# A change to a kernel

A Trainium2 kernel in raw Bass. Each change is traced through the code before it is run; then its result is given, and at the end why.

## The inputs

From the reference program:

~~~python
kernel_name = 'mk_decoder_postln_d1_seqx_r8_78e86b'
~~~

The reference program's inputs, by name, type and shape:

~~~text
x: float32 [16, 56, 256]
ctx_2048: float32 [16, 1500, 256]
mask_BxSxS2_ff0: float32 [16, 56, 1500]
L0_attn_Wq: float32 [256, 256]
L0_attn_bq: float32 [256]
L0_attn_Wk: float32 [256, 256]
L0_attn_bk: float32 [256]
L0_attn_Wv: float32 [256, 256]
L0_attn_bv: float32 [256]
L0_attn_Wo: float32 [256, 256]
L0_attn_bo: float32 [256]
L0_xattn_wq: float32 [256, 256]
L0_xattn_bq: float32 [256]
L0_xattn_wk: float32 [256, 256]
L0_xattn_bk: float32 [256]
L0_xattn_wv: float32 [256, 256]
L0_xattn_bv: float32 [256]
L0_xattn_wo: float32 [256, 256]
L0_xattn_bo: float32 [256]
L0_ffn_gate_w: float32 [8, 256]
L0_ffn_W: float32 [256, 256]
L0_ffn_atoms: float32 [64, 2048]
L0_ffn_expert_atom_weights: float32 [8, 64]
L0_ffn_importance: float32 [8, 2048]
L0_ffn_mask_idx: int32 [2048]
~~~

## The kernel

This version passes the check below. Parts that the changes do not touch are left out, as marked.

~~~python
import concourse.bass as bass
from concourse import mybir
from contextlib import ExitStack
F32 = mybir.dt.float32
F32R = mybir.dt.float32r
BF16 = mybir.dt.bfloat16
I32 = mybir.dt.int32
U32 = mybir.dt.uint32
ALU = mybir.AluOpType
ACT = mybir.ActivationFunctionType
AX = mybir.AxisListType
B, S, D = 16, 56, 256
H, DH = 16, 16
L = 1500
P = 128
KT = D // P
T = B * S
TT = 2 * S
NT = T // TT
HALF = T // 2
HT = HALF // TT
LT = 125
LC = 500
NC = L // LC
TC = LC // LT
NL = L // LT
NP = H // 2
PD = 2 * DH
PN = 2 * S
GP = P // PD
SCALE = DH ** -0.5
QMAX = 127.0
QEPS = 1e-8
LN_EPS = 1e-5
ROUND = 1.5 * 2.0 ** 23
BIG = 3.0e38
def split(ap, n):
    return ap.rearrange("p (a b) -> p a b", a=n)
def self_attention_phase(nc, io, keep):
    ctx = ExitStack()
    with ctx:
        sb = lambda n, s, d=F32: ctx.enter_context(nc.sbuf_tensor(n, s, d))
        sem = lambda n: ctx.enter_context(nc.semaphore(n))
        WK, WV, WQ, WO, XK, XV, XQ = range(7)
# ... lines 45 to 61 left out
        def tokens_in(buf):
            return buf[0:TT].rearrange("p u n c -> p (u n c)")[:, 0:NT * D].rearrange("p (i d) -> p i d", i=NT)
# ... lines 64 to 89 left out
        ps = ctx.enter_context(nc.psum_tensor("psA", [P, 8, 512], F32))
# ... lines 91 to 142 left out
        def column(ap):
            return ap.rearrange("(k p) -> p k", k=KT)
        def row(ap, n):
            return ap.unsqueeze(0).broadcast_to([n, D])
        with nc.Block() as block:
# ... lines 148 to 195 left out
                def weight_transpose(k):
                    pe.wait_ge(w_in[k], 16)
                    if k >= 2:
                        pe.wait_ge(wT_act, k - 1)
                    if k >= 6:
                        pe.wait_ge(wT_lo, k - 5)
                    for m in range(KT):
                        for e in range(KT):
                            last = nc.tensor.transpose(ps[:, 6 + k % 2, m * D + e * P:m * D + (e + 1) * P],
                                                       w_raw[:, k, e, m * P:(m + 1) * P], keep["ident"][:])
                    last.then_inc(wT_in_psum, 1)
# ... lines 207 to 294 left out
                def weight_out(k):
                    act.wait_ge(wT_in_psum, k + 1)
                    src = ps[:, 6 + k % 2]
                    if k < XK:
                        dst = wT[:, k]
                    else:
                        dst = keep["wkT_hi" if k == XK else "wvT_hi"][:]
                    nc.scalar.activation(dst, split(src, KT), ACT.Copy).then_inc(wT_act, 1)
# ... lines 303 to 331 left out
            def _(dve):
# ... lines 333 to 363 left out
                def weight_lo(k):
                    dve.wait_ge(wT_act, k + 1)
                    hi = keep["wkT_hi" if k == XK else "wvT_hi"]
                    lo = keep["wkT_lo" if k == XK else "wvT_lo"]
                    nc.vector.tensor_tensor(lo[:], split(ps[:, 6 + k % 2], KT), hi[:].bitcast(F32), ALU.subtract).then_inc(wT_lo, 1)
# ... lines 369 to 400 left out
                for h in range(2):
# ... lines 402 to 410 left out
                    dve.wait_ge(x_steps, 4 * h + 2)
                    nc.vector.reciprocal(x_inv[:, g], x_scale[:, g]).then_inc(x_steps, 1)
                    dve.wait_ge(x_steps, 4 * h + 3)
                    for i in range(h * HT, (h + 1) * HT):
# ... lines 415 to 420 left out
                    nc.vector.tensor_scalar(x_intT[:, :, h * HALF:(h + 1) * HALF], split(psb[:, 4 + h, 0:KT * HALF], KT),
                                            -QMAX, None, ALU.max).then_inc(x_intT_ready, 1)
                dve.wait_ge(row_ready, 1)
                for i in range(NT):
# ... lines 425 to 428 left out
                for h in range(2):
                    g = slice(h * HT, (h + 1) * HT)
                    dve.wait_ge(q_scaled_ready, (h + 1) * HT)
                    nc.vector.tensor_tensor(query[:, g], q_scaled[:, g], xbq_row[:].unsqueeze(1).broadcast_to([TT, HT, D]), ALU.add).then_inc(query_ready, HT)
                dve.wait_ge(mask_ready, 1)
                for n in range(4):
# ... lines 435 to 438 left out
                    for e in range(2):
                        nc.vector.tensor_scalar(qbd[:, m, bs, e], src, head_mask[:, e:e + 1], None, ALU.mult).then_inc(qbd_ready, 1)
                for n in range(4):
                    m, h = n % 2, n // 2
# ... lines 443 to 445 left out
UNITS = [
# ... lines 447 to 449 left out
    ([("K", 0, 1)], [("K", 0, 2)]),
    ([("V", 1, 0)], [("V", 2, 0)]),
    ([("V", 3, 0)], [("V", 4, 0)]),
    ([("K", 1, 0)], [("K", 1, 1)]),
    ([("K", 1, 2)], [("V", 5, 0)]),
]
RESULT_AFTER = {0: 0, 2: 1, 4: 2, 6: 3}
UNITS_R = [(before, after + ([("R", RESULT_AFTER[t], 0)] if t in RESULT_AFTER else [])) for t, (before, after) in enumerate(UNITS)]
def ordered(units):
    return {u: n for n, u in enumerate(u for before, after in units for u in before + after)}
AT, AT_R = ordered(UNITS), ordered(UNITS_R)
ORDER = list(AT)
NU, NR = len(AT), len(RESULT_AFTER)
NU2 = 2 * NU + NR
AT_LAST = {("R", k, 0): k for k in range(NR)}
HI = [u for u in ORDER if u[0] != "V"]
HI_AT = {u: n for n, u in enumerate(HI)}
NHI = len(HI)
R_STEPS = 11
def units_before(half, a):
    if isinstance(half, int) and half == 0:
        return NU * (1 + a)
    return half * NU2 + NU - NR + a * (NU + NR)
PREPARE_AT = {3: 1, 7: 2, 10: 3, 12: 4, 14: 5, 16: 6}
TB = 3
E, A_ATOMS, NS = 8, 64, 2048
EST = 3
STACK = 3
def cross_attention_phase(nc, io, keep):
    ctx = ExitStack()
    with ctx:
        sb = lambda n, s, d=F32: ctx.enter_context(nc.sbuf_tensor(n, s, d))
        sem = lambda n: ctx.enter_context(nc.semaphore(n))
# ... lines 483 to 511 left out
        room = v_sb[:, 1].rearrange("p l d -> p (l d)")
        wo_raw, w_raw, wo_tmp = (split(room[:, n * KT * D:(n + 1) * KT * D], KT) for n in range(3))
        diag = split(room[:, 3 * KT * D:3 * KT * D + KT * P], KT)
        wo_int = split(room[:, 4 * KT * D:4 * KT * D + KT * D // 2].bitcast(BF16), KT)
        ones = room[:, 5 * KT * D:5 * KT * D + TT]
        bo_row = room[0:TT, 5 * KT * D + TT:5 * KT * D + TT + D]
        gate = probsT[0:E].rearrange("p h j n -> p (h j n)")[:, 0:NS]
        atoms = scores[0:A_ATOMS].rearrange("p h l -> p (h l)")[:, 0:NS]
        w8_lo = k_stack[0:E, NP - 2:NP].rearrange("p k l -> p (k l)")[:, 0:NS]
        wo_scale = sb("wo_scale", [P, KT])
        wo_inv = sb("wo_inv", [P, KT])
        gate_raw = sb("gate_raw", [E, D])
        atom_w = sb("atom_w", [E, A_ATOMS])
# ... lines 525 to 530 left out
        ps_scores = ctx.enter_context(nc.psum_tensor("ps_scores", [P, NC, 512], F32))
        ps_T = ctx.enter_context(nc.psum_tensor("ps_T", [P, 2, 512], F32))
        ps_proj = ctx.enter_context(nc.psum_tensor("ps_proj", [P, 2, 512], F32))
        psb_proj, psb_scores = ps_proj[:, :, :].bitcast(BF16), ps_scores[:, :, :].bitcast(BF16)
        ps_out = ctx.enter_context(nc.psum_tensor("ps_out", [P, 512], F32))
# ... lines 536 to 541 left out
        unit_out = sem("unit_out")
# ... lines 543 to 556 left out
        load = {n: sem(f"in_{n}") for n in ("wo", "w", "gate", "atom_w", "atoms", "imp", "bo", "bv")}
# ... lines 558 to 561 left out
        W_T, GATE_T, WO_T, SCALE_ROW, ATOM_T, DELTAS = range(1, 7)
        prepared_in_psum = sem("prepared_in_psum")
        prepared_out = sem("prepared_out")
        wT_lo_ready = sem("wfT_lo_ready")
        atom_steps = sem("atom_steps")
        atom_exp = sem("atom_exp")
        gate_exp = sem("gate_exp")
        gate_steps = sem("gate_steps")
        w8_hi_ready = sem("w8_hi_ready")
        w8_lo_ready = sem("w8_lo_ready")
        w_stacked = sem("w_stacked")
        x1_bo_ready = sem("x1_bo_ready")
        def q_rows(src, b):
            return src[:, :, b].rearrange("m (k r) n -> r (m k) n", r=PD)
        with nc.Block() as block:
            @block.sync
            def _(sp):
                def load_chunk(b, c):
                    sp.dma_start(context[:, c * TC:(c + 1) * TC],
                                 io["ctx"][b, c * LC:(c + 1) * LC].rearrange("(j p) d -> p j d", p=LT)).then_inc(ctx_in[c], 16)
                def load_mask(b, a):
                    for e in range(2):
                        sp.dma_start(mask_sb[e * S:(e + 1) * S, a], io["mask"][b]).then_inc(mask_in[a], 16)
                def load_q(b, a):
                    for g, src in enumerate(("q_hi", "q_lo", "q_hi")):
                        sp.dma_start(q_stack[g * PD:(g + 1) * PD, a].bitcast(F32), q_rows(io[src], b)).then_inc(q_in[a], 16)
                def load_weights():
                    rows = lambda w: w.rearrange("(k p) d -> p k d", p=P)
                    row = lambda v: v.unsqueeze(0).broadcast_to([TT, D])
                    sp.dma_start(wo_raw, rows(io["L0_xattn_wo"])).then_inc(load["wo"], 16)
                    sp.dma_start(w_raw, rows(io["L0_ffn_W"])).then_inc(load["w"], 16)
                    sp.dma_start(gate_raw[:], io["L0_ffn_gate_w"]).then_inc(load["gate"], 16)
                    sp.dma_start(atom_w[:], io["L0_ffn_expert_atom_weights"]).then_inc(load["atom_w"], 16)
                    sp.dma_start(gate, io["L0_ffn_importance"]).then_inc(load["imp"], 16)
                    sp.dma_start(atoms, io["L0_ffn_atoms"]).then_inc(load["atoms"], 16)
                    sp.dma_start(bo_row, row(io["L0_xattn_bo"])).then_inc(load["bo"], 16)
                    sp.dma_start(keep["bv_row"][:], row(io["L0_xattn_bv"])).then_inc(load["bv"], 16)
                def k_out(first, at, m):
                    return first + at[("K", m, NC - 1)] + 1 + 2
                def stack_k(m):
                    for k in range(GP):
                        rows = slice(k * PD, (k + 1) * PD)
                        for g, src in enumerate((k_hi, k_hi, k_lo)):
                            sp.dma_start(k_stack[g * PD:(g + 1) * PD, m * GP + k].bitcast(F32), src[rows].bitcast(F32)).then_inc(k_in[m * GP + k], 16)
                def batch(b, half, a, at, project, load):
                    if project:
                        first = units_before(half, a)
                        for c in range(NC):
                            if load:
                                sp.wait_ge(unit_in_psum, first + at[("X", c, 1)] + 1)
                                load_chunk(b + 2, c)
                        sp.wait_ge(unit_out, k_out(first, at, 0))
                        stack_k(0)
                        if load:
                            sp.wait_ge(scores_ready, (b + 1) * NP)
                            load_mask(b + 2, a)
                            load_q(b + 2, a)
                        sp.wait_ge(unit_out, k_out(first, at, 1))
                        stack_k(1)
                for c in range(NC):
                    load_chunk(0, c)
                load_weights()
                for a in range(2):
                    load_q(a, a)
                    load_mask(a, a)
                for c in range(NC):
                    sp.wait_ge(unit_in_psum, AT[("X", c, 1)] + 1)
                    load_chunk(1, c)
                sp.wait_ge(unit_out, k_out(0, AT, 0))
                stack_k(0)
                sp.wait_ge(w8_lo_ready, 1)
                w_stack = keep["w_stack"]
                sp.dma_start(w_stack[E:2 * E].bitcast(F32), w8_lo.bitcast(F32)).then_inc(w_stacked, 16)
                sp.dma_start(w_stack[2 * E:3 * E].bitcast(F32), w_stack[0:E].bitcast(F32)).then_inc(w_stacked, 16)
                sp.wait_ge(w_stacked, 32)
                sp.wait_ge(unit_out, k_out(0, AT, 1))
                stack_k(1)
                for a in range(2):
# ... lines 640 to 645 left out
            def _(pool):
                nc.gpsimd.memset(minus_half[:], -0.5).then_inc(half_set, 1)
                pool.wait_ge(half_set, 1)
                for i in range(NT):
                    pool.wait_ge(var_ready, i + 1)
                    nc.gpsimd.tensor_tensor(rstd[:, i:i + 1], var_eps[:, i:i + 1], minus_half[:, i:i + 1], ALU.pow).then_inc(rstd_ready, 1)
            @block.tensor
            def _(pe):
                def terms(w_hi, w_lo, x_hi, x_lo):
                    return ((w_hi, x_hi), (w_hi, x_lo), (w_lo, x_hi))
                def result(first, at, k):
# ... lines 657 to 662 left out
                    elif k == 1:
                        pe.wait_ge(unit_out, first + at[("R", 0, 0)] + 1 + 2)
                        for e in range(2):
                            dst = ps_proj[0:TT, bank, 0:D].rearrange("p (k e d) -> p k e d", k=NP, e=2)[:, :, e]
# ... lines 667 to 673 left out
                    else:
                        pe.wait_ge(unit_out, first + at[("R", 2, 0)] + 1 + 2)
                        for m in range(KT):
                            last = nc.tensor.matmul(ps_proj[0:TT, bank, 0:D], r_intT[:, m], keep["wo_intT"][:, m], start=m == 0, stop=m == KT - 1)
# ... lines 678 to 708 left out
                def scores_of(b, half, a, t, before):
                    if t == 0:
                        pe.wait_ge(q_in[a], 16 * STACK * (half + 1))
                    pe.wait_ge(k_in[t], 16 * STACK * (b + 1))
                    if before:
                        pe.wait_ge(scores_ready, b * NP + t)
                    for c in range(NC):
                        last = nc.tensor.matmul(ps_scores[0:PN, c, 0:LC], q_stack[:, a, t], k_stack[:, t, c * LC:(c + 1) * LC],
                                                start=True, stop=True)
                        if c == 0 and not before:
                            last.then_inc(values_done, 2)
                    last.then_inc(scores_in_psum, 1)
                def transposes(b, t, k):
                    if k == 0:
                        pe.wait_ge(probs_ready, b * NP + t + 1)
                    if k < 2:
                        pe.wait_ge(probsT_act, 2 * (b * NP + t) + k + 1)
                    else:
                        pe.wait_ge(probsT_dve, b * NP + t + 1)
                    for j in range(TC):
                        last = nc.tensor.transpose(ps_T[0:LT, (TB * t + k) % 2, j * PN:(j + 1) * PN],
                                                   scores[:, t % 2, (k * TC + j) * LT:(k * TC + j + 1) * LT], keep["ident"][0:PN, 0:PN])
                    last.then_inc(probsT_in_psum, 1)
# ... lines 732 to 747 left out
                def batch(b, half, a, slots, at):
                    project = bool(at)
                    for t in range(NP):
                        transposes(b, t, 0)
                        transposes(b, t, 1)
                        if t + 2 < NP:
                            scores_of(b, half, a, t + 2, True)
                        elif project:
                            scores_of(b + 1, half + a, 1 - a, t + 2 - NP, True)
                        transposes(b, t, 2)
                        before, after = slots[t]
                        for u in before:
                            unit(units_before(half, a), at, half if u[0] == "R" else b + 1, u, 1 - a)
                        values(b, half, a, t, range(0, 2 * TC))
                        for u in after:
                            unit(units_before(half, a), at, half if u[0] == "R" else b + 1, u, 1 - a)
                        values(b, half, a, t, range(2 * TC, NL))
                def prepare(n):
                    if n == 1:
                        pe.wait_ge(load["w"], 16)
                        for m in range(KT):
                            for e in range(KT):
                                last = nc.tensor.transpose(ps_scores[:, 0, m * D + e * P:m * D + (e + 1) * P], w_raw[:, e, m * P:(m + 1) * P], keep["ident"][:])
                        last.then_inc(prepared_in_psum, 1)
                        pe.wait_ge(load["gate"], 16)
                        for m in range(KT):
                            last = nc.tensor.transpose(ps_out[:, m * E:(m + 1) * E], gate_raw[:, m * P:(m + 1) * P], keep["ident"][0:E, 0:E])
                        last.then_inc(prepared_in_psum, 1)
                    if n == 2:
                        pe.wait_ge(wo_int_ready, 1)
                        for m in range(KT):
                            for e in range(KT):
                                last = nc.tensor.transpose(psb_scores[:, 1, m * D + e * P:m * D + (e + 1) * P], wo_int[:, e, m * P:(m + 1) * P], keep["ident_b"][:])
                        last.then_inc(prepared_in_psum, 1)
                        pe.wait_ge(ones_set, 1)
                        pe.wait_ge(diag_ready, KT)
                        for e in range(KT):
                            last = nc.tensor.matmul(ps_scores[0:TT, 2, e * P:(e + 1) * P], ones, diag[:, e], start=True, stop=True)
                        last.then_inc(prepared_in_psum, 1)
                    if n == 3:
                        pe.wait_ge(atom_steps, 3)
                        pe.wait_ge(prepared_out, GATE_T)
                        nc.tensor.transpose(ps_out[0:A_ATOMS, 0:E], atom_pn[:], keep["ident"][0:E, 0:E]).then_inc(prepared_in_psum, 1)
                    if n == 4:
                        pe.wait_ge(prepared_out, ATOM_T)
                        pe.wait_ge(wT_lo_ready, 1)
                        pe.wait_ge(load["atoms"], 16)
                        for c in range(NS // 512):
                            dst = ps_scores[0:E, c] if c < NC else ps_T[0:E, 0]
                            last = nc.tensor.matmul(dst, atom_pT[:], atoms[:, c * 512:(c + 1) * 512], start=True, stop=True)
                        last.then_inc(prepared_in_psum, 1)
# ... lines 799 to 815 left out
            def _(act):
                def unit_hi(first, at, n, u):
                    kind, p, q = u
                    if kind in "VR":
                        return
                    act.wait_ge(unit_in_psum, first + at[u] + 1)
                    src = ps_proj[:, at[u] % 2, 0:LC]
                    if kind == "X":
                        nc.scalar.activation(cT_hi[:, q, p * LC:(p + 1) * LC], src, ACT.Copy).then_inc(hi_ready, 1)
                    else:
                        if q == 0:
                            for k in range(GP):
                                done = n * 16 * STACK if p == 0 else (n + 1) * 16 * STACK
                                other = (1 - p) * GP + k
                                if p == 1 or not isinstance(n, int) or n > 0:
                                    act.wait_ge(k_in[other], done)
                        nc.scalar.activation(k_hi[:, q * LC:(q + 1) * LC], src, ACT.Identity,
                                             bias=keep["xbk"][:, p:p + 1]).then_inc(hi_ready, 1)
                def exponentials(b, t):
                    act.wait_ge(scores_ready, b * NP + t + 1)
                    nc.scalar.activation(scores[:, t % 2], scores[:, t % 2], ACT.Exp, scale=-1.0, bias=shift[:, t % 2:t % 2 + 1],
                                         accum_out=keep["sums"][:, b, t:t + 1]).then_inc(probs_ready, 1)
                def batch(b, half, a, slots, at):
                    project = bool(at)
                    for t in range(NP):
                        act.wait_ge(values_done, b * NP + t + 1)
                        for k in (1, 2):
                            act.wait_ge(probsT_in_psum, TB * (b * NP + t) + k + 1)
                            nc.scalar.activation(probsT[:, t % 2, k * TC:(k + 1) * TC],
                                                 ps_T[0:LT, (TB * t + k) % 2, 0:TC * PN].rearrange("p (j n) -> p j n", j=TC),
                                                 ACT.Copy).then_inc(probsT_act, 1)
                        for u in slots[t][0] + slots[t][1]:
                            unit_hi(units_before(half, a), at, b + 1, u)
                        if t + 2 < NP:
                            exponentials(b, t + 2)
                        elif project:
                            exponentials(b + 1, t + 2 - NP)
                    act.wait_ge(values_done, (b + 1) * NP + 2)
                    nc.scalar.activation(keep["outT"][:, a], ps_out[:, 0:2 * PN], ACT.Copy).then_inc(out_copied, 1)
                nc.scalar.activation(keep["credit"][:, 1:2], keep["ident"][:, 0:1], ACT.Copy).then_inc(probsT_act, 2)
                nc.scalar.activation(keep["credit"][:, 2:3], keep["ident"][:, 0:1], ACT.Copy).then_inc(out_copied, 1)
                def prepare(n):
                    if n == 1:
                        act.wait_ge(prepared_in_psum, W_T)
                        nc.scalar.activation(keep["wT_hi"][:], split(ps_scores[:, 0], KT), ACT.Copy).then_inc(prepared_out, 1)
                        act.wait_ge(prepared_in_psum, GATE_T)
                        nc.scalar.activation(keep["gateT"][:], split(ps_out[:, 0:KT * E], KT), ACT.Copy).then_inc(prepared_out, 1)
                        act.wait_ge(atom_steps, 1)
                        nc.scalar.activation(atom_p[:], atom_w[:], ACT.Exp, bias=atom_shift[:, 0:1], accum_out=atom_sum[:, 0:1]).then_inc(atom_exp, 1)
                        act.wait_ge(load["imp"], 16)
                        nc.scalar.activation(gate, gate, ACT.Exp, scale=-1.0).then_inc(gate_exp, 1)
                    if n == 2:
                        act.wait_ge(prepared_in_psum, WO_T)
                        nc.scalar.activation(keep["wo_intT"][:], split(psb_scores[:, 1, 0:KT * D], KT), ACT.Copy).then_inc(prepared_out, 1)
                        act.wait_ge(prepared_in_psum, SCALE_ROW)
                        nc.scalar.activation(keep["wo_scale_row"][:], ps_scores[0:TT, 2, 0:D], ACT.Copy).then_inc(prepared_out, 1)
                    if n == 3:
                        act.wait_ge(prepared_in_psum, ATOM_T)
                        nc.scalar.activation(atom_pT[:], ps_out[0:A_ATOMS, 0:E], ACT.Copy).then_inc(prepared_out, 1)
                    if n == 5:
                        act.wait_ge(gate_steps, 4)
                        nc.scalar.activation(keep["w_stack"][0:E], gate, ACT.Copy).then_inc(w8_hi_ready, 1)
                for n, u in enumerate(ORDER):
                    unit_hi(0, AT, 0, u)
# ... lines 880 to 890 left out
            def _(dve):
                def result(first, at, tile, k):
# ... lines 893 to 895 left out
                    if k == 0:
                        nc.vector.reciprocal(rsum[:], keep["sums"][:, bass.ds(2 * tile, 2)]).then_inc(r_steps, 1)
                        dve.wait_ge(r_steps, done + 1)
                        nc.vector.tensor_tensor(r_norm[:], ps_proj[0:PN, bank].rearrange("p (k d) -> p k d", d=PD),
                                                rsum[:].rearrange("p b k -> p (b k)").unsqueeze(2).broadcast_to([PN, 2 * NP, PD]),
                                                ALU.mult).then_inc(unit_out, 1)
                    elif k == 1:
                        nc.vector.tensor_tensor(r_sb[:], ps_proj[0:TT, bank, 0:D], keep["bv_row"][:], ALU.add).then_inc(unit_out, 1)
                        dve.wait_ge(unit_out, first + at[("R", 1, 0)] + 1 + 2)
                        nc.vector.tensor_reduce(r_scale[:], r_sb[:], AX.X, ALU.max, apply_absolute_value=True).then_inc(r_steps, 1)
                        dve.wait_ge(r_steps, done + 2)
                        nc.vector.tensor_scalar(r_scale[:], r_scale[:], 1.0 / QMAX, QEPS, ALU.mult, ALU.max).then_inc(r_steps, 1)
                        dve.wait_ge(r_steps, done + 3)
                        nc.vector.reciprocal(r_inv[:], r_scale[:]).then_inc(r_steps, 1)
                        dve.wait_ge(r_steps, done + 4)
                        nc.vector.tensor_scalar(r_tmp[:], r_sb[:], r_inv[:, 0:1], ROUND, ALU.mult, ALU.add).then_inc(r_steps, 1)
# ... lines 912 to 915 left out
                    else:
                        nc.vector.scalar_tensor_tensor(out=r_tmp[:], in0=ps_proj[0:TT, bank, 0:D], scalar=r_scale[:, 0:1],
                                                       in1=keep["wo_scale_row"][:], op0=ALU.mult, op1=ALU.mult).then_inc(unit_out, 1)
                        dve.wait_ge(unit_out, first + at[("R", 3, 0)] + 1 + 2)
                        nc.vector.tensor_tensor(resid[:], r_tmp[:], x1[:, tile], ALU.add).then_inc(r_steps, 1)
                        dve.wait_ge(r_steps, done + 6)
                        nc.vector.bn_stats(stats[:], resid[:]).then_inc(r_steps, 1)
# ... lines 923 to 925 left out
                        dve.wait_ge(r_steps, done + 9)
                        nc.vector.tensor_scalar(var_eps[:, bass.ds(tile, 1)], mv[:, 1:2], LN_EPS, None, ALU.add).then_inc(var_ready, 1)
                def centre(tile):
                    dve.wait_ge(rstd_ready, tile + 1)
                    nc.vector.tensor_scalar(x2[:, tile], resid[:], mv[:, 0:1], rstd[:, bass.ds(tile, 1)], ALU.subtract, ALU.mult).then_inc(r_steps, 2)
                def unit_rest(first, at, n, u, a):
                    kind, p, q = u
                    bank = at[u] % 2
                    if kind == "R":
                        result(first, at, n, p)
                        return
                    if kind == "V":
                        dve.wait_ge(unit_in_psum, first + at[u] + 1)
                        nc.vector.tensor_copy(v_sb[0:LT, a, 2 * p:2 * p + 2], split(ps_proj[0:LT, bank], 2)).then_inc(unit_out, 1)
                        return
                    dve.wait_ge(hi_ready, n * NHI + HI_AT[u] + 1)
                    if kind == "X":
                        c = slice(p * LC, (p + 1) * LC)
                        nc.vector.tensor_tensor(cT_lo[:, q, c], ps_proj[:, bank, 0:LC], cT_hi[:, q, c].bitcast(F32),
                                                ALU.subtract).then_inc(unit_out, 1)
                    else:
                        c = slice(q * LC, (q + 1) * LC)
                        nc.vector.scalar_tensor_tensor(out=k_lo[:, c], in0=ps_proj[:, bank, 0:LC], scalar=keep["xbk"][:, p:p + 1],
                                                       in1=k_hi[:, c].bitcast(F32), op0=ALU.add, op1=ALU.subtract).then_inc(unit_out, 1)
                def masked_scores(b, half, a, t, before):
                    if t == 0:
                        dve.wait_ge(mask_in[a], 32 * (half + 1))
                    if before:
                        dve.wait_ge(probsT_in_psum, TB * (b * NP + t - 1))
                    if before:
                        dve.wait_ge(wait_taken, b * NP + t)
                    dve.wait_ge(scores_in_psum, b * NP + t + 1)
                    nc.vector.memset(wait_cell[:], 0.0).then_inc(wait_taken, 1)
                    nc.vector.tensor_tensor_reduce(out=split(scores[:, t % 2], NC), in0=ps_scores[0:PN, :, 0:LC],
                                                   in1=split(mask_sb[:, a], NC), scale=-1.0, scalar=BIG, op0=ALU.add, op1=ALU.min,
                                                   accum_out=shift[:, t % 2:t % 2 + 1]).then_inc(scores_ready, 1)
                def batch(b, half, a, slots, at):
                    project = bool(at)
                    for t in range(NP):
                        dve.wait_ge(values_done, b * NP + t + 1)
                        dve.wait_ge(probsT_in_psum, TB * (b * NP + t) + 1)
                        nc.vector.tensor_copy(probsT[:, t % 2, 0:TC],
                                              ps_T[0:LT, (TB * t) % 2, 0:TC * PN].rearrange("p (j n) -> p j n", j=TC)).then_inc(probsT_dve, 1)
                        if t + 2 < NP:
                            masked_scores(b, half, a, t + 2, True)
                        elif project:
                            masked_scores(b + 1, half + a, 1 - a, t + 2 - NP, True)
                        for u in slots[t][0] + slots[t][1]:
                            unit_rest(units_before(half, a), at, half - 1 if u[0] == "R" else b + 1, u, 1 - a)
                    if at is AT_R:
                        centre(half - 1)
                nc.vector.memset(keep["credit"][:, 0:1], 0.0).then_inc(unit_out, 2)
                def prepare(n):
                    if n == 1:
                        nc.vector.memset(ones, 1.0).then_inc(ones_set, 1)
                        dve.wait_ge(load["wo"], 16)
                        nc.vector.tensor_reduce(wo_scale[:], wo_raw, AX.X, ALU.max, apply_absolute_value=True).then_inc(wo_steps, 1)
                        dve.wait_ge(load["atom_w"], 16)
                        nc.vector.tensor_reduce(atom_shift[:], atom_w[:], AX.X, ALU.max, negate=True).then_inc(atom_steps, 1)
                        dve.wait_ge(wo_steps, 1)
                        nc.vector.tensor_scalar(wo_scale[:], wo_scale[:], 1.0 / QMAX, QEPS, ALU.mult, ALU.max).then_inc(wo_steps, 1)
                        dve.wait_ge(wo_steps, 2)
                        nc.vector.reciprocal(wo_inv[:], wo_scale[:]).then_inc(wo_steps, 1)
                        for e in range(KT):
                            nc.vector.tensor_scalar(diag[:, e], keep["ident"][:], wo_scale[:, e:e + 1], None, ALU.mult).then_inc(diag_ready, 1)
                        dve.wait_ge(wo_steps, 3)
                        for e in range(KT):
                            nc.vector.tensor_scalar(wo_tmp[:, e], wo_raw[:, e], wo_inv[:, e:e + 1], ROUND, ALU.mult, ALU.add).then_inc(wo_steps, 1)
                        dve.wait_ge(wo_steps, 5)
                        nc.vector.tensor_scalar(wo_tmp, wo_tmp, ROUND, QMAX, ALU.subtract, ALU.min).then_inc(wo_steps, 1)
                        dve.wait_ge(wo_steps, 6)
                        nc.vector.tensor_scalar(wo_int, wo_tmp, -QMAX, None, ALU.max).then_inc(wo_int_ready, 1)
                        dve.wait_ge(prepared_out, W_T)
                        nc.vector.tensor_tensor(keep["wT_lo"][:], split(ps_scores[:, 0], KT), keep["wT_hi"][:].bitcast(F32), ALU.subtract).then_inc(wT_lo_ready, 1)
                    if n == 2:
                        dve.wait_ge(atom_exp, 1)
                        nc.vector.reciprocal(atom_rsum[:], atom_sum[:]).then_inc(atom_steps, 1)
                        dve.wait_ge(atom_steps, 2)
                        nc.vector.tensor_scalar(atom_pn[:], atom_p[:], atom_rsum[:, 0:1], None, ALU.mult).then_inc(atom_steps, 1)
                        dve.wait_ge(gate_exp, 1)
                        nc.vector.tensor_scalar(gate, gate, 1.0, None, ALU.add).then_inc(gate_steps, 1)
                    if n == 3:
                        dve.wait_ge(gate_steps, 1)
                        nc.vector.reciprocal(gate, gate).then_inc(gate_steps, 1)
                        dve.wait_ge(load["bo"], 16)
                        nc.vector.tensor_tensor(x1[:], x1[:], bo_row.unsqueeze(1).broadcast_to([TT, NT, D]), ALU.add).then_inc(x1_bo_ready, 1)
                    if n == 5:
                        dve.wait_ge(prepared_in_psum, DELTAS)
                        dve.wait_ge(gate_steps, 2)
                        g = gate[:, 0:NC * 512].rearrange("p (a b) -> p a b", a=NC)
                        nc.vector.tensor_tensor(g, ps_scores[0:E, 0:NC], g, ALU.mult).then_inc(gate_steps, 1)
                        g = gate[:, NC * 512:NS]
                        nc.vector.tensor_tensor(g, ps_T[0:E, 0], g, ALU.mult).then_inc(gate_steps, 1)
                    if n == 6:
                        dve.wait_ge(w8_hi_ready, 1)
                        nc.vector.tensor_tensor(w8_lo, gate, keep["w_stack"][0:E].bitcast(F32), ALU.subtract).then_inc(w8_lo_ready, 1)
                for n, u in enumerate(ORDER):
                    unit_rest(0, AT, 0, u, 0)
                    prepare(PREPARE_AT.get(n, 0))
                dve.wait_ge(w8_lo_ready, 1)
                dve.wait_ge(x1_bo_ready, 1)
                dve.wait_ge(load["bv"], 16)
                masked_scores(0, 0, 0, 0, False)
                masked_scores(0, 0, 0, 1, False)
                for a in range(2):
                    batch(a, 0, a, UNITS, AT)
                with dve.Fori(1, B // 2 - 1) as i:
                    batch(2 * i, i, 0, UNITS_R, AT_R)
                    batch(2 * i + 1, i, 1, UNITS, AT)
                batch(B - 2, B // 2 - 1, 0, UNITS_R, AT_R)
                batch(B - 1, B // 2 - 1, 1, [([], [])] * NP, {})
                for k in range(NR):
                    unit_rest(units_before(B // 2 - 1, 1), AT_LAST, NT - 1, ("R", k, 0), 0)
                centre(NT - 1)
def kept(nc, ctx):
    sb = lambda n, s, d=F32: ctx.enter_context(nc.sbuf_tensor(n, s, d))
    return {
# ... lines 1043 to 1053 left out
        "credit": sb("credit", [P, 4]),
# ... lines 1055 to 1062 left out
NST = NS // P
CLIP = 50.0
def feed_forward_phase(nc, io, keep):
    ctx = ExitStack()
    with ctx:
        sb = lambda n, s, d=F32: ctx.enter_context(nc.sbuf_tensor(n, s, d))
        sem = lambda n: ctx.enter_context(nc.semaphore(n))
# ... lines 1070 to 1107 left out
        ps = ctx.enter_context(nc.psum_tensor("psC", [P, 8, 512], F32))
        load = {n: sem(f"in_{n}") for n in ("idx_row", "idx_col")}
# ... lines 1110 to 1137 left out
        def row(ap, n, width=D):
            return ap.unsqueeze(0).broadcast_to([n, width])
        def half(h):
            return slice(h * HALF, (h + 1) * HALF)
        def tiles(h):
            return range(h * HT, (h + 1) * HT)
        UNIT = [(h, j) for h in range(2) for j in range(NST)]
        LAG = 2
        with nc.Block() as block:
# ... lines 1147 to 1192 left out
                def dense(h):
                    for m in range(KT):
                        e = slice(m * P, (m + 1) * P)
                        mm = [t for k in range(KT) for t in ((wT_hi[:, k, e], x2T_hi[:, k, half(h)]), (wT_hi[:, k, e], x2T_lo[:, k, half(h)]),
                                                             (wT_lo[:, k, e], x2T_hi[:, k, half(h)]))]
                        for n, (w, x) in enumerate(mm):
                            nc.tensor.matmul(ps[:, 4 + 2 * h + m, 0:HALF], w, x, start=n == 0, stop=False)
                dense(0)
                def gather(n):
                    h, j = UNIT[n]
                    if n >= 2:
                        pe.wait_ge(xg_copied, n - 1)
                    mm = [(pick_c[:, m, j * P:(j + 1) * P], part[:, m, half(h)]) for m in range(KT) for part in (x2T_hi, x2T_lo)]
                    for k, (w, x) in enumerate(mm):
                        last = nc.tensor.matmul(ps[:, n % 2, 0:HALF], w, x, start=k == 0, stop=k == len(mm) - 1)
                    last.then_inc(xg_in_psum, 1)
                def values(n):
                    h, j = UNIT[n]
                    if n >= 2:
                        pe.wait_ge(prod_ready, n - 1)
                    if j == 0:
                        pe.wait_ge(c_stacked[h], 32)
                    nc.tensor.matmul(ps[:, 2 + n % 2, 0:HALF], w_stack[:, j * P:(j + 1) * P], c_stack[:, half(h)],
                                     start=True, stop=True).then_inc(vals_in_psum, 1)
                def scatter(n):
                    h, j = UNIT[n]
                    pe.wait_ge(prod_lo_ready, n + 1)
                    for m in range(KT):
                        for part in (prod_hi, prod_lo):
                            last = nc.tensor.matmul(ps[:, 4 + 2 * h + m, 0:HALF], pick_r[:, j, m * P:(m + 1) * P], part[:, n % 3],
                                                    start=False, stop=j == NST - 1 and part is prod_lo)
                    last.then_inc(contributed, 1)
                def back(h):
                    pe.wait_ge(ff_copied, KT * (h + 1))
                    for j, i in enumerate(tiles(h)):
                        for m in range(KT):
                            last = nc.tensor.transpose(ps[0:TT, 4 + 2 * h + j // 2, (j % 2) * D + m * P:(j % 2) * D + (m + 1) * P],
                                                       ffT[:, m, i * TT:(i + 1) * TT], keep["ident"][:])
                        if j % 2:
                            last.then_inc(ff_in_psum, 1)
# ... lines 1233 to 1264 left out
                def routing_hi(h):
                    act.wait_ge(combT_in_psum, h + 1)
                    nc.scalar.activation(c_stack[0:E, half(h)], ps[0:E, 7, 0:HALF], ACT.Copy).then_inc(c_hi_ready, 1)
                def gathered(n):
                    act.wait_ge(xg_in_psum, n + 1)
                    if n >= 2:
                        act.wait_ge(prod_ready, n - 1)
                    nc.scalar.activation(xg_sb[:, n % 2], ps[:, n % 2, 0:HALF], ACT.Copy).then_inc(xg_copied, 1)
# ... lines 1273 to 1291 left out
            def _(dve):
                def normalise(h):
                    g = slice(h * HT, (h + 1) * HT)
                    for i in tiles(h):
                        nc.vector.bn_stats(stats[:, i], resid3[:, i]).then_inc(stats_ready, 1)
                    for i in tiles(h):
                        dve.wait_ge(stats_ready, i + 1)
                        nc.vector.bn_aggr(mv[:, i], stats[:, i]).then_inc(mv_ready, 1)
                    dve.wait_ge(mv_ready, (h + 1) * HT)
                    nc.vector.tensor_scalar(var_eps[:, g], mv[:, g, 1], LN_EPS, None, ALU.add).then_inc(var_ready, 1)
                def centre(h):
                    dve.wait_ge(rstd_ready, h + 1)
                    for i in tiles(h):
                        nc.vector.tensor_scalar(y_sb[:, i], resid3[:, i], mv[:, i, 0:1], rstd[:, i:i + 1], ALU.subtract, ALU.mult).then_inc(y_ready, 1)
# ... lines 1306 to 1322 left out
                def routed(ins, wait=True):
                    step[0] += 1
                    ins.then_inc(route_steps, 1)
                    if wait:
                        dve.wait_ge(route_steps, step[0])
# ... lines 1328 to 1349 left out
                def finish(h):
                    for j, i in enumerate(tiles(h)):
                        if j % 2 == 0:
                            dve.wait_ge(ff_in_psum, 2 * h + j // 2 + 1)
                        nc.vector.tensor_tensor(resid3[:, i], ps[0:TT, 4 + 2 * h + j // 2, (j % 2) * D:(j % 2 + 1) * D], x2[:, i], ALU.add).then_inc(resid3_ready, 1)
                    dve.wait_ge(resid3_ready, (h + 1) * HT)
                    normalise(h)
# ... lines 1357 to 1367 left out
ROUTE_STEPS = 2 * NT + 11
def build_program(nc, io):
    with ExitStack() as ctx:
        keep = kept(nc, ctx)
        self_attention_phase(nc, io, keep)
        cross_attention_phase(nc, io, keep)
        feed_forward_phase(nc, io, keep)
_INS = ["x", "ctx_2048", "mask_BxSxS2_ff0",
# ... lines 1376 to 1378 left out
def kernel(**inputs):
# ... lines 1380 to 1384 left out
    arrays, io = {}, {}
    for name in _INS:
        a = np.ascontiguousarray(inputs[name])
        arrays[f"in_{name}"] = a
        io[name] = nc.dram_tensor(f"in_{name}", a.shape, mb.dt.from_np(a.dtype), kind="ExternalInput").ap()
    io["ctx"], io["mask"] = io["ctx_2048"], io["mask_BxSxS2_ff0"]
    io["out"] = nc.dram_tensor("out_0", (B, S, D), F32, kind="ExternalOutput").ap()
    for name in ("q_hi", "q_lo"):
        io[name] = nc.dram_tensor(name, (KT, P, B, PN), F32, kind="Internal").ap()
    build_program(nc, io)
    r = run_bass_kernel_spmd(nc, [arrays], core_ids=[0])
    return r.results[0]["out_0"]
~~~

## The check

Each version is built for the chip and then run in the instruction-level simulator with its race detector on. The run must end, and the outputs must be finite and agree with the reference within bounds. A version can fail by a data race, a semaphore race, a deadlock, NaN or inf, wrong values, a read of memory that it has not written, or a refusal by the build. The simulator fills memory that was never written with NaN and refuses most reads of bytes that still belong to an earlier tile.

## Change 1, to the kernel above

~~~diff
--- before.py
+++ after.py
@@ -453,7 +453,7 @@
     ([("K", 1, 0)], [("K", 1, 1)]),
     ([("K", 1, 2)], [("V", 5, 0)]),
 ]
-RESULT_AFTER = {0: 0, 2: 1, 4: 2, 6: 3}
+RESULT_AFTER = {0: 0, 3: 1, 5: 2, 6: 3}
 UNITS_R = [(before, after + ([("R", RESULT_AFTER[t], 0)] if t in RESULT_AFTER else [])) for t, (before, after) in enumerate(UNITS)]
 def ordered(units):
     return {u: n for n, u in enumerate(u for before, after in units for u in before + after)}
@@ -515,6 +515,7 @@
         wo_int = split(room[:, 4 * KT * D:4 * KT * D + KT * D // 2].bitcast(BF16), KT)
         ones = room[:, 5 * KT * D:5 * KT * D + TT]
         bo_row = room[0:TT, 5 * KT * D + TT:5 * KT * D + TT + D]
+        importance = sb("importance", [P, E * NS // P])
         gate = probsT[0:E].rearrange("p h j n -> p (h j n)")[:, 0:NS]
         atoms = scores[0:A_ATOMS].rearrange("p h l -> p (h l)")[:, 0:NS]
         w8_lo = k_stack[0:E, NP - 2:NP].rearrange("p k l -> p (k l)")[:, 0:NS]
@@ -567,6 +568,8 @@
         atom_exp = sem("atom_exp")
         gate_exp = sem("gate_exp")
         gate_steps = sem("gate_steps")
+        gate_stored = sem("gate_stored")
+        gate_in = sem("gate_in")
         w8_hi_ready = sem("w8_hi_ready")
         w8_lo_ready = sem("w8_lo_ready")
         w_stacked = sem("w_stacked")
@@ -585,6 +588,8 @@
                 def load_q(b, a):
                     for g, src in enumerate(("q_hi", "q_lo", "q_hi")):
                         sp.dma_start(q_stack[g * PD:(g + 1) * PD, a].bitcast(F32), q_rows(io[src], b)).then_inc(q_in[a], 16)
+                def wide(ap):
+                    return ap.rearrange("e (a c) -> (e a) c", c=E * NS // P)
                 def load_weights():
                     rows = lambda w: w.rearrange("(k p) d -> p k d", p=P)
                     row = lambda v: v.unsqueeze(0).broadcast_to([TT, D])
@@ -592,7 +597,7 @@
                     sp.dma_start(w_raw, rows(io["L0_ffn_W"])).then_inc(load["w"], 16)
                     sp.dma_start(gate_raw[:], io["L0_ffn_gate_w"]).then_inc(load["gate"], 16)
                     sp.dma_start(atom_w[:], io["L0_ffn_expert_atom_weights"]).then_inc(load["atom_w"], 16)
-                    sp.dma_start(gate, io["L0_ffn_importance"]).then_inc(load["imp"], 16)
+                    sp.dma_start(importance[:], wide(io["L0_ffn_importance"])).then_inc(load["imp"], 16)
                     sp.dma_start(atoms, io["L0_ffn_atoms"]).then_inc(load["atoms"], 16)
                     sp.dma_start(bo_row, row(io["L0_xattn_bo"])).then_inc(load["bo"], 16)
                     sp.dma_start(keep["bv_row"][:], row(io["L0_xattn_bv"])).then_inc(load["bv"], 16)
@@ -627,6 +632,10 @@
                 for c in range(NC):
                     sp.wait_ge(unit_in_psum, AT[("X", c, 1)] + 1)
                     load_chunk(1, c)
+                sp.wait_ge(gate_steps, 2)
+                sp.dma_start(wide(io["gate"]), importance[:]).then_inc(gate_stored, 16)
+                sp.wait_ge(gate_stored, 16)
+                sp.dma_start(gate, io["gate"]).then_inc(gate_in, 16)
                 sp.wait_ge(unit_out, k_out(0, AT, 0))
                 stack_k(0)
                 sp.wait_ge(w8_lo_ready, 1)
@@ -844,12 +853,14 @@
                             nc.scalar.activation(probsT[:, t % 2, k * TC:(k + 1) * TC],
                                                  ps_T[0:LT, (TB * t + k) % 2, 0:TC * PN].rearrange("p (j n) -> p j n", j=TC),
                                                  ACT.Copy).then_inc(probsT_act, 1)
-                        for u in slots[t][0] + slots[t][1]:
+                        for u in slots[t][0]:
                             unit_hi(units_before(half, a), at, b + 1, u)
                         if t + 2 < NP:
                             exponentials(b, t + 2)
                         elif project:
                             exponentials(b + 1, t + 2 - NP)
+                        for u in slots[t][1]:
+                            unit_hi(units_before(half, a), at, b + 1, u)
                     act.wait_ge(values_done, (b + 1) * NP + 2)
                     nc.scalar.activation(keep["outT"][:, a], ps_out[:, 0:2 * PN], ACT.Copy).then_inc(out_copied, 1)
                 nc.scalar.activation(keep["credit"][:, 1:2], keep["ident"][:, 0:1], ACT.Copy).then_inc(probsT_act, 2)
@@ -863,7 +874,7 @@
                         act.wait_ge(atom_steps, 1)
                         nc.scalar.activation(atom_p[:], atom_w[:], ACT.Exp, bias=atom_shift[:, 0:1], accum_out=atom_sum[:, 0:1]).then_inc(atom_exp, 1)
                         act.wait_ge(load["imp"], 16)
-                        nc.scalar.activation(gate, gate, ACT.Exp, scale=-1.0).then_inc(gate_exp, 1)
+                        nc.scalar.activation(importance[:], importance[:], ACT.Exp, scale=-1.0).then_inc(gate_exp, 1)
                     if n == 2:
                         act.wait_ge(prepared_in_psum, WO_T)
                         nc.scalar.activation(keep["wo_intT"][:], split(psb_scores[:, 1, 0:KT * D], KT), ACT.Copy).then_inc(prepared_out, 1)
@@ -959,22 +970,28 @@
                     nc.vector.tensor_tensor_reduce(out=split(scores[:, t % 2], NC), in0=ps_scores[0:PN, :, 0:LC],
                                                    in1=split(mask_sb[:, a], NC), scale=-1.0, scalar=BIG, op0=ALU.add, op1=ALU.min,
                                                    accum_out=shift[:, t % 2:t % 2 + 1]).then_inc(scores_ready, 1)
-                def batch(b, half, a, slots, at):
+                def units_rest(b, half, a, slots, at, t, after):
+                    for u in slots[t][after]:
+                        unit_rest(units_before(half, a), at, half - 1 if u[0] == "R" else b + 1, u, 1 - a)
+                def batch(b, half, a, slots, at, former=None):
                     project = bool(at)
+                    now = (b, half, a, slots, at)
                     for t in range(NP):
                         dve.wait_ge(values_done, b * NP + t + 1)
                         dve.wait_ge(probsT_in_psum, TB * (b * NP + t) + 1)
                         nc.vector.tensor_copy(probsT[:, t % 2, 0:TC],
                                               ps_T[0:LT, (TB * t) % 2, 0:TC * PN].rearrange("p (j n) -> p j n", j=TC)).then_inc(probsT_dve, 1)
+                        if t > 0:
+                            units_rest(*now, t - 1, 1)
+                        elif former:
+                            units_rest(*former, NP - 1, 1)
                         if t + 2 < NP:
                             masked_scores(b, half, a, t + 2, True)
                         elif project:
                             masked_scores(b + 1, half + a, 1 - a, t + 2 - NP, True)
-                        for u in slots[t][0] + slots[t][1]:
-                            unit_rest(units_before(half, a), at, half - 1 if u[0] == "R" else b + 1, u, 1 - a)
+                        units_rest(*now, t, 0)
                     if at is AT_R:
                         centre(half - 1)
-                nc.vector.memset(keep["credit"][:, 0:1], 0.0).then_inc(unit_out, 2)
                 def prepare(n):
                     if n == 1:
                         nc.vector.memset(ones, 1.0).then_inc(ones_set, 1)
@@ -1003,15 +1020,15 @@
                         dve.wait_ge(atom_steps, 2)
                         nc.vector.tensor_scalar(atom_pn[:], atom_p[:], atom_rsum[:, 0:1], None, ALU.mult).then_inc(atom_steps, 1)
                         dve.wait_ge(gate_exp, 1)
-                        nc.vector.tensor_scalar(gate, gate, 1.0, None, ALU.add).then_inc(gate_steps, 1)
+                        nc.vector.tensor_scalar(importance[:], importance[:], 1.0, None, ALU.add).then_inc(gate_steps, 1)
+                        dve.wait_ge(gate_steps, 1)
+                        nc.vector.reciprocal(importance[:], importance[:]).then_inc(gate_steps, 1)
                     if n == 3:
-                        dve.wait_ge(gate_steps, 1)
-                        nc.vector.reciprocal(gate, gate).then_inc(gate_steps, 1)
                         dve.wait_ge(load["bo"], 16)
                         nc.vector.tensor_tensor(x1[:], x1[:], bo_row.unsqueeze(1).broadcast_to([TT, NT, D]), ALU.add).then_inc(x1_bo_ready, 1)
                     if n == 5:
                         dve.wait_ge(prepared_in_psum, DELTAS)
-                        dve.wait_ge(gate_steps, 2)
+                        dve.wait_ge(gate_in, 16)
                         g = gate[:, 0:NC * 512].rearrange("p (a b) -> p a b", a=NC)
                         nc.vector.tensor_tensor(g, ps_scores[0:E, 0:NC], g, ALU.mult).then_inc(gate_steps, 1)
                         g = gate[:, NC * 512:NS]
@@ -1027,13 +1044,18 @@
                 dve.wait_ge(load["bv"], 16)
                 masked_scores(0, 0, 0, 0, False)
                 masked_scores(0, 0, 0, 1, False)
-                for a in range(2):
-                    batch(a, 0, a, UNITS, AT)
+                def plain(half, a):
+                    return 2 * half + a, half, a, UNITS, AT
+                def finishing(half):
+                    return 2 * half, half, 0, UNITS_R, AT_R
+                batch(*plain(0, 0))
+                batch(*plain(0, 1), former=plain(0, 0))
                 with dve.Fori(1, B // 2 - 1) as i:
-                    batch(2 * i, i, 0, UNITS_R, AT_R)
-                    batch(2 * i + 1, i, 1, UNITS, AT)
-                batch(B - 2, B // 2 - 1, 0, UNITS_R, AT_R)
-                batch(B - 1, B // 2 - 1, 1, [([], [])] * NP, {})
+                    batch(*finishing(i), former=plain(i - 1, 1))
+                    batch(*plain(i, 1), former=finishing(i))
+                last = B // 2 - 1
+                batch(*finishing(last), former=plain(last - 1, 1))
+                batch(B - 1, last, 1, [([], [])] * NP, {}, former=finishing(last))
                 for k in range(NR):
                     unit_rest(units_before(B // 2 - 1, 1), AT_LAST, NT - 1, ("R", k, 0), 0)
                 centre(NT - 1)
@@ -1391,6 +1413,7 @@
     io["out"] = nc.dram_tensor("out_0", (B, S, D), F32, kind="ExternalOutput").ap()
     for name in ("q_hi", "q_lo"):
         io[name] = nc.dram_tensor(name, (KT, P, B, PN), F32, kind="Internal").ap()
+    io["gate"] = nc.dram_tensor("gate", (E, NS), F32, kind="Internal").ap()
     build_program(nc, io)
     r = run_bass_kernel_spmd(nc, [arrays], core_ids=[0])
     return r.results[0]["out_0"]
~~~

### Trace

1. Diff in order.
- `RESULT_AFTER` becomes {0: 0, 3: 1, 5: 2, 6: 3}; `UNITS_R` and `AT_R` change with it, `NR` stays 4.
- New SBUF tensor `importance` [128, 128] F32, 512 bytes per partition.
- New semaphores `gate_stored` and `gate_in`.
- New helper `wide`; the importance load now goes to `importance[:]`.
- SP stores `importance` to `io["gate"]`, waits, and loads `gate` from it, before `stack_k(0)`.
- ACT batch: the second slot group moves behind `exponentials`. ACT Exp now runs on `importance`.
- DVE batch: the second slot group of trip t moves to trip t+1, or to the next batch through `former`. The `memset` of `keep["credit"][:, 0:1]` with `.then_inc(unit_out, 2)` is removed.
- DVE add and reciprocal run on `importance` in `prepare(2)`; `prepare(5)` waits `gate_in`, 16.
- The main sequence passes `former`; a DRAM tensor `gate` (8, 2048) is added.

2. Shapes of the gate path. E * NS // P = 8 * 2048 / 128 = 128. `"e (a c) -> (e a) c"` with c=128 gives a=16 and 8*16 = 128 rows of 128 columns, matching `importance`. The DRAM side is contiguous, so (e a) merges. The reload `sp.dma_start(gate, io["gate"])` is [8, 2048] on both sides.

3. Order of the gate path. The load raises `load["imp"]` to 16 and ACT waits on it before Exp. `gate_exp` 1 releases the DVE add (`gate_steps` 1), `dve.wait_ge(gate_steps, 1)` precedes the reciprocal (2), and SP waits for 2 before storing. `sp.wait_ge(gate_stored, 16)` separates the DRAM write from the DRAM read; the Trainium skill's DMA page requires exactly such a completion wait, since a shared queue does not order a DRAM read after a DRAM write. DVE waits `gate_in` 16 before multiplying into `gate`. The two multiplies give `gate_steps` 3 and 4, which meets ACT's `gate_steps, 4`. Every new byte is written before it is read.

4. Does the new SP wait block something? SP stops at `gate_steps` 2 after the chunk loads for batch 1. DVE reaches that in `prepare(2)`, after unit 7, using data already requested by `load_weights`. No printed line of that preparation waits for `stack_k(0)`. Not a cycle.

5. ACT reordering. In trip t, ACT does the `before` units, then `exponentials(b, t + 2)`, which needs `scores_ready` from DVE's `masked_scores(t+2)`. DVE issues that before `units_rest(*now, t, 0)` and before the `after` units of t, but behind the `after` units of t-1, whose `hi_ready` ACT supplied at the end of its trip t-1. The two engines agree.

6. DVE delayed units. Order for trip 0 of a batch: probsT copy, the former batch's slot 7 `after`, scores for 2, slot 0 `before`. Trip 1: slot 0 `after`, scores for 3, slot 1 `before`. The sequence of units is still before/after by trip, so numbering by `ordered` holds. R3 sits after slot 6 and is run in trip 7, ahead of `centre(half - 1)`. In `former=plain(i - 1, 1)`, `a` is 1, `half` is i-1 and the target tile becomes b+1 = 2i, as before. The last batch drains `finishing(last)` slot 7 at its trip 0.

7. Removed credit. Who increments `unit_out`? In the printed lines, each DVE unit by 1, and formerly the memset by 2. The diff adds no replacement. ACT's two remaining credit instructions go to `probsT_act` and `out_copied`, not `unit_out`. Waits still count the credit: `k_out` returns `first + at[("K", m, NC - 1)] + 1 + 2`, and `result` uses `+ 1 + 2`.

8. Can later units make up the shortfall? For SP, `k_out(0, AT, 1)`: ("K", 1, 2) is second last of `UNITS`, index NU-2, so the wait is NU+1. The prologue on DVE gives exactly NU. SP therefore holds `stack_k(1)` until a unit of batch 0 finishes. That one alone might be met late, if PE issues such a unit.

9. The PE unit's own bank wait is in omitted lines and is not guessed at. The printed DVE waits decide. In `result`, k == 1:
`nc.vector.tensor_tensor(r_sb[:], ...).then_inc(unit_out, 1)`
`dve.wait_ge(unit_out, first + at[("R", 1, 0)] + 1 + 2)`
Take the first `finishing(1)` batch: half 1, a 0, first = NU2 + NU - NR = 3*NU. That is the prologue's NU plus two plain batches of NU each, so `first` contains no credit. When R1 completes, `unit_out` = first + at + 1. The wait asks for two more.

10. Who could supply the two? Only DVE unit instructions, and they stand behind this wait in DVE's own stream. The Trainium skill's page on PSUM calls the VectorE queue strict FIFO, and the wait is met in program order, so the value stays 2 short for ever. The same happens at R3: `first + at[("R", 3, 0)] + 1 + 2`. The final drain shows it again: with `AT_LAST` R1 the value is first+2 against a wait of first+4.

11. Could an omitted line increment `unit_out` by 2? In the passing code the threshold equals completed units plus the removed credit exactly, so a second supply would have made that wait meaningless; nothing in the diff adds one. PE waits `first + at[("R", 0, 0)] + 1 + 2` before R1 too, and a stall may come even before the DVE one.

12. Forecast. The gate path and delayed units close. The removal of the credit leaves every `+ 2` wait on `unit_out` two short, and at R1 DVE waits for increments only its own later instructions could make. This is certain on every schedule that gets there, and any earlier stall from the same shortage has the same class. A deadlock is expected.

Verdict before the run: it deadlocks (chance of passing: 3 in 100).

### Result

The version deadlocked.

~~~text
DeadlockException: Deadlock detected!
simulate(): machine quiescent with 37 timeline(s) still parked — deadlock:
  core 0 I-4075: parked on SemWait { wait: SyncWait { sync_type: semaphore, id: 172, ant_name: Some("unit_in_psum"), wait_mode: sem_ge_imm, wait_value: Some(1), wait_reg: None }, receive_overhead_ns: 8 }
  core 0 I-4908: parked on SemWait { wait: SyncWait { sync_type: semaphore, id: 173, ant_name: Some("hi_ready"), wait_mode: sem_ge_imm, wait_value: Some(1), wait_reg: None }, receive_overhead_ns: 7 }
[cut]
~~~

## Trying a fix

Step 7 found it: the removed DVE memset gave `unit_out` 2. Cut as it is, the message shows `unit_in_psum` and `hi_ready` parked at 1, so not even the first unit completes, likely at PE's unprinted bank wait. A repair must restore the 2 before the prologue.

~~~diff
--- before.py
+++ after.py
@@ -993,4 +993,5 @@
                     if at is AT_R:
                         centre(half - 1)
+                nc.vector.memset(keep["credit"][:, 0:1], 0.0).then_inc(unit_out, 2)
                 def prepare(n):
                     if n == 1:
~~~

The memset runs ahead of every DVE unit, so all printed `+ 2` thresholds on `unit_out` are met again and both banks start free. No space is added. The risk is what the early stall hid: the postponed V5 now follows the first `probsT` copy of the next batch, so PE's values need their own wait on it, likely in left-out lines. The printed gate path and loop counts agree. Chance of passing: 86 in 100.

The patched version passed the check.

The run confirms that the restored memset ends the deadlock and that the rest of the change passes with it; the patched version was not run on a chip. The patch cures the fault, takes back only the removed line and adds no new order. PE's bank wait in the cause, and the wait before PE's values in the forecast, are guesses at left-out lines, and the pass does not show which wait orders V5.

## Why change 1 failed

The rule, from the code, is that a wait needs an increment that does not itself stand behind that wait. Before the change the memset's two counts on `unit_out` met this: they came in DVE's stream ahead of every unit, and waits such as `return first + at[("K", m, NC - 1)] + 1 + 2` still count them. A chip, not run, would hang too.

The trace in hindsight. The forecast was right, and step 7 decided it: the removed credit has no replacement while the `+ 2` waits stay.

Step 9, "The printed DVE waits decide", is false for this run: the parked waits are `unit_in_psum` 1 and `hi_ready` 1, before any unit finished, so R1 was never reached. Step 8, "The prologue on DVE gives exactly NU", is false here: it finished 0 units. The arithmetic at R1 (`first` = 3*NU, two short) and in the drain (first + 2 against first + 4) recounts correctly.

Step 11 left open an earlier stall from the same shortage, and the result bears that out. Step 9 set the left-out PE wait aside; the PE wait that step 11 quotes is the printed one before R1.

To carry over. When a change deletes an instruction that increments a semaphore, compare each wait on that semaphore with the sum of the remaining increments that do not themselves stand behind that wait.
